# A change to a kernel

A Trainium2 kernel in raw Bass. Each change is traced through the code before it is run; then its result is given, and at the end why.

## The inputs

From the reference program:

~~~python
kernel_name = 'mk_xattn_ffn_d1_seqx_r8_4c5127'
~~~

The reference program's inputs, by name, type and shape:

~~~text
x: float32 [32, 64, 256]
ctx_2048: float32 [32, 64, 256]
L0_xattn_ln_w: float32 [256]
L0_xattn_ln_b: float32 [256]
L0_xattn_wq: float32 [2048, 256]
L0_xattn_wq_scale: float32 []
L0_xattn_q_in_scale: float32 [256]
L0_xattn_wqx: float32 [2048, 256]
L0_xattn_wqx_scale: float32 []
L0_xattn_qx_in_scale: float32 [256]
L0_xattn_wk: float32 [1024, 256]
L0_xattn_wk_scale: float32 []
L0_xattn_k_in_scale: float32 [256]
L0_xattn_wv: float32 [1024, 256]
L0_xattn_wv_scale: float32 []
L0_xattn_v_in_scale: float32 [256]
L0_xattn_w_kv_x: float32 [2048, 256]
L0_xattn_qln_w: float32 [128]
L0_xattn_qln_b: float32 [128]
L0_xattn_kln_w: float32 [128]
L0_xattn_kln_b: float32 [128]
L0_xattn_qxln_w: float32 [128]
L0_xattn_qxln_b: float32 [128]
L0_xattn_kxln_w: float32 [128]
L0_xattn_kxln_b: float32 [128]
L0_xattn_wproj: float32 [256, 4096]
L0_xattn_proj_w_scale: float32 []
L0_xattn_proj_in_scale: float32 []
L0_xattn_proj_smooth: float32 [4096]
L0_ffn_router_w: float32 [256, 8]
L0_ffn_w1: float32 [8, 256, 1024]
L0_ffn_w2: float32 [8, 512, 256]
L0_ffn_w_gate: float32 [256, 1024]
L0_ffn_w_up: float32 [256, 1024]
L0_ffn_w_down: float32 [1024, 256]
~~~

## The kernel

This version passes the check below. Parts that the changes do not touch are left out, as marked.

~~~python
from contextlib import ExitStack
import concourse.bass as bass
from concourse import mybir
F32 = mybir.dt.float32
F16 = mybir.dt.float16
BF16 = mybir.dt.bfloat16
U16 = mybir.dt.uint16
U32 = mybir.dt.uint32
I32 = mybir.dt.int32
ALU = mybir.AluOpType
ACT = mybir.ActivationFunctionType
AX = mybir.AxisListType
RADD = bass.bass_isa.ReduceOp.add
RMAX = bass.bass_isa.ReduceOp.max
P = 128
B, S, H = 32, 64, 256
T = B * S
NT = T // P
KT = H // P
D = 128
NH, G = 16, 8
HPG = NH // G
BANK = 512
HC = BANK // D
# ... lines 25 to 27 left out
NG = 2 * (NK + NQ + NV)
KP = 2 * NH
EPS = 1e-5
SCALE = float(D) ** -0.5
FP8_MAX = 448.0
DOWN = 2.0 ** -8
MAGIC = 1.5 * 2.0 ** 30
EXPONENT = 0x7F800000
E, F, SF = 8, 512, 1024
FK = F // P
ET = (2 * T + E * (P - 1)) // P
TURN = 4
CODE = TURN + 2
NJ = 3 + 2 * E
XS = 2.0 ** 8
WTOP = 2.0 ** 12
CA = 2.0 ** -2
AC = CA / (WTOP * XS)
# ... lines 46 to 59 stand in the diff
        def bank(name, stack=top):
            return stack.enter_context(nc.psum_tensor(name, [P, BANK], F32))
        def sem(name):
            return top.enter_context(nc.semaphore(name))
        x_sb = sb("x_sb", [P, NT, H], F32)
        col = sb("col", [P, NCOL], F32)
        ident = sb("ident", [P, P], F32)
        epsc = sb("epsc", [P, 1], F32)
        neghalf = sb("neghalf", [P, NT], F32)
        ident16 = sb("ident16", [P, P], F16)
        xbuf = nc.dram_tensor("xbuf", [ET * P, 2 * H], F16, kind="Internal").ap()
        ybuf = nc.dram_tensor("ybuf", [2 * T + ET * P, H], F32, kind="Internal").ap()
        home = nc.dram_tensor("home", [P * ET, 1], I32, kind="Internal").ap()
        st3 = sb("st3", [P, NT, 6], F32)
        mv3 = sb("mv3", [P, NT, 2], F32)
        ve3 = sb("ve3", [P, NT], F32)
        rs3 = sb("rs3", [P, NT], F32)
        EARLY = 12
        def moments(dve, tiles):
            for t in tiles:
                dve.bn_aggr(mv3[:, t, :], st3[:, t, :]).then_inc(s["mv3_done"], 1)
        def rstd3(pool, n, tiles):
            a, b = tiles.start, tiles.stop
            pool.wait_ge(s["mv3_done"], b)
            pool.tensor_scalar(ve3[:, a:b], mv3[:, a:b, 1], EPS, None, ALU.add).then_inc(s["ve3"], 1)
# ... lines 85 to 91 stand in the diff
        ctxl = sb("ctxl", [P, KT, T], F16, attn)
        wproj = sb("wproj", [P, KP, H], F16, attn)
        unit = sb("unit", [P, 5], F32, attn)
        unit2 = sb("unit2", [P, 5], F32, attn)
# ... lines 96 to 104 stand in the diff
                 "iota_done a_done ones_set before_set mv3_done n3_done xT_done t3_done router_done both_done "
                 "rank_done xl_done gap_done egap_done route_step st3_done xn_done xnh_done scattered wl_done "
# ... lines 107 to 113 stand in the diff
            if not (isinstance(count, int) and count <= 0):
                eng.wait_ge(s[name], count)
        def flat(ap):
            return ap.rearrange("p a b -> p (a b)")
        def row(ap, i):
# ... lines 119 to 140 stand in the diff
            unit1 = sb("unit1", [P, 5], F32, ph)
# ... lines 142 to 305 stand in the diff
                dve.wait_ge(s["small_done"], 3)
# ... lines 307 to 316 stand in the diff
                dve.wait_ge(s["sinv_done"], 1)
                for j in range(4):
                    dve.tensor_scalar(snorm[:, j, :], ins[:, j, :], sinv[:, j:j + 1], None, ALU.mult)\
                        .then_inc(s["small_done"], 1)
                dve.wait_ge(s["small_done"], 11)
                dve.tensor_scalar(unit[:, 0:4], unit1[:, 0:4], 1 / DOWN, None, ALU.mult)
# ... lines 323 to 415 stand in the diff
            ssq = sb("ssq", [P, 2, NN, HC], F32, ph)
            var = sb("var", [P, 2, NN, HC], F32, ph)
            vareps = sb("vareps", [P, 2, NN, HC], F32, ph)
            root = sb("root", [P, 2, NN, HC], F32, ph)
            rstd = sb("rstd", [P, 2, NN, HC], F32, ph)
            nrm = sb("nrm", [P, NN, BANK], F32, ph)
            kT = sb("kT", [P, 2, GU, P], F32, ph)
            qT = sb("qT", [P, 2, GU * 2, HPG * S], F32, ph)
            v = sb("v", [P, 4, GU, D], F32, ph)
            prob = sb("prob", [P, 2, GU * 2, S], F32, ph)
            mx = sb("mx", [P, 2, GU * 2], F32, ph)
            sm = sb("sm", [P, 2, GU * 2], F32, ph)
            rc = sb("rc", [P, 2, GU * 2], F32, ph)
            probT = sb("probT", [P, 2, GU, P], F32, ph)
            cat16 = sb("cat16", [P, GU * HPG, P], BF16, ph)
            catq = sb("catq", [P, 2, GU * HPG, P], F16, ph)
            zero = sb("zero", [P, 2 * H], F16, ph)
            b_pj = [bank(f"b_pj{n}", ph) for n in range(2)]
            b_tr = bank("b_tr", ph)
# ... lines 435 to 439 left out
            def wide(ap, n):
                return ap.unsqueeze(2).to_broadcast([P, ap.shape[1], n])
# ... lines 442 to 457 left out
            def _(sp):
                sp.wait_ge(s["zero_set"], 1)
                with sp.Fori(0, ET) as t:
                    sp.dma_start(xbuf[bass.ts(t, P), :], zero[:, :]).then_inc(s["xbuf_zero"], 16)
                sp.wait_ge(s["xbuf_zero"], 16 * ET)
            def pe_project(c):
                def step(pe, i, r):
                    n, kind, u = 4 * (4 * i + r) + c, r // 2, r % 2
                    after(pe, "raw_done", n - 1)
                    o = b_pj[c % 2][:, :]
                    at = (8 * kind + (u, 2 + 2 * u, 3 + 2 * u, 6 + u)[c]) * BANK
# ... lines 469 to 479 left out
            def pe_transpose(c):
                def step(pe, i, r):
# ... lines 482 to 491 left out
                    last.then_inc(s["t_done"], 1)
                return step
            def pe_scores(pe, i, r):
                N = 4 * i + r
# ... lines 496 to 502 left out
            def pe_probT(pe, i, r):
                N = 4 * i + r
# ... lines 505 to 509 left out
            def pe_values(pe, i, r):
                N = 4 * i + r
# ... lines 512 to 528 left out
            def act_raw(c):
                def step(act, i, r):
                    N = 4 * i + r
                    act.wait_ge(s["proj_done"], 4 * N + c + 1)
                    bk = b_pj[c % 2][:, :]
                    if c < NN:
                        m = NN * N + c
                        after(act, "ssq_done", m - 1)
                        act.activation(sq[:, (r * NN + c) % 2, :], bk, ACT.Square).then_inc(s["sq_done"], 1)
                        after(act, "norm_done", m - 2 * NN + 1)
                        act.activation(raw[:, r % 2, c, :], bk, ACT.Copy).then_inc(s["raw_done"], 1)
                    else:
                        after(act, "pv_done", N - 3)
                        dst = flat(v[:, r, :, :])
                        j = JV if r < 2 else 4
                        act.activation(dst, bk, ACT.Copy, scale=unit[:, j:j + 1]).then_inc(s["raw_done"], 1)
                return step
            def act_tev(c):
                def step(act, i, r):
                    N, kind = 4 * i + r, r // 2
# ... lines 549 to 551 left out
                    dst = kT[:, r % 2, :, :] if c == 0 else qT[:, r % 2, (c - 1) * 4:c * 4, :]
                    at = C_HLN + 2 * ((HLN_K if c == 0 else HLN_Q) + kind)
                    act.activation(flat(dst), b_tr[:, :], ACT.Identity, scale=col[:, at:at + 1],
                                   bias=col[:, at + 1:at + 2]).then_inc(s["tev_done"], 1)
# ... lines 556 to 560 left out
            def act_ptev(act, i, r):
                N = 4 * i + r
# ... lines 563 to 565 left out
            def dve_squares(c):
                def step(dve, i, r):
# ... lines 568 to 570 left out
                    dve.tensor_reduce(ssq[:, r % 2, c, :], sq[:, (r * NN + c) % 2, :].rearrange("p (a b) -> p a b", b=D),
                                      axis=AX.X, op=ALU.add).then_inc(s["ssq_done"], 1)
                return step
            def dve_norm(c):
                def step(dve, i, r):
                    N = 4 * i + r
# ... lines 577 to 584 left out
            def dve_max(dve, i, r):
                N = 4 * i + r
# ... lines 587 to 589 left out
            def dve_sub(dve, i, r):
                N = 4 * i + r
# ... lines 592 to 606 left out
            def dve_cat(dve, i, r):
                N = 4 * i + r
# ... lines 609 to 616 left out
            def dve_clip(dve, i, r):
                N = 4 * i + r
# ... lines 619 to 622 left out
            def dve_round(dve, i, r):
                dst = flat(catq[:, r % 2, :, :]).bitcast(U16)
# ... lines 625 to 637 left out
            def pool_rstd(q):
                def step(pool, i, r):
                    N, kind = 4 * i + r, r // 2
# ... lines 641 to 693 left out
        with ExitStack() as ph:
# ... lines 695 to 709 left out
            ones = w2l[:, E - 1, :].bitcast(F32)[:, 3 * P:4 * P]
# ... lines 711 to 723 left out
            base = sb("base", [P, E], F32, ph)
# ... lines 725 to 838 left out
            def dve_low(dve, job):
                j, n, size, high, low = job
# ... lines 841 to 843 left out
            def act_square(act, job):
                j, n, size, high, low = job
# ... lines 846 to 848 left out
            def act_high(act, job):
                j, n, size, high, low = job
# ... lines 851 to 909 left out
            def _(act):
# ... lines 911 to 938 left out
                def high(act, g, f):
                    n = NF * g + f
                    act.wait_ge(s["a_done"], n + 1)
                    after(act, "ys_done", n - AB + 1)
                    act.activation(ah[f % AB][:, :], a32[f % 2][:, :], ACT.Copy).then_inc(s["ah_done"], 1)
                run_slots3(act, [(0, gate), (0, weights), (0, high)])
            @block.vector
            def _(dve):
# ... lines 947 to 952 left out
                def norm3(g):
# ... lines 954 to 957 left out
                    for t in range(4):
                        at = 4 * g + t
# ... lines 960 to 963 left out
                for g in range(NGT):
# ... lines 965 to 967 left out
                    for k in range(KT):
                        at = slice(g * BANK, (g + 1) * BANK)
# ... lines 970 to 1066 left out
                def low(dve, g, f):
                    n = NF * g + f
                    dve.wait_ge(s["ah_done"], n + 1)
                    dve.scalar_tensor_tensor(al[f % AB][:, :], a32[f % 2][:, :], 1.0, ah[f % AB][:, :],
                                             ALU.mult, ALU.subtract).then_inc(s["al_done"], 1)
# ... lines 1072 to 1077 left out
                def scale(dve, g, f):
# ... lines 1079 to 1093 left out
        with ExitStack() as ph:
# ... lines 1095 to 1152 left out
            def _(pe):
# ... lines 1154 to 1160 left out
                def first(t, n, e):
                    pe.wait_ge(s["gl_done"], t + 1)
                    after(pe, "ea_done", t - 1)
                    for k in range(KT):
                        for m, (xx, w) in enumerate(((gh, w1h), (gh, w1l), (gl, w1h))):
                            for c, o in enumerate((b_g[n], b_u[n])):
                                at = k * 2 * F + c * F
# ... lines 1168 to 1178 left out
                def second(t, n, e):
                    pe.wait_ge(s["aTl_done"], t + 1)
                    after(pe, "ysb_done", t)
                    for c in range(FK):
                        for m, (a, w) in enumerate(((aTh, w2h), (aTh, w2l), (aTl, w2h))):
                            last = pe.matmul(b_y[:, 0:H], a[n][:, c * P:(c + 1) * P],
                                             w[:, bass.ds(e, 1), c * H:(c + 1) * H].rearrange("p a b -> p (a b)"),
                                             start=(c == 0 and m == 0), stop=(c == FK - 1 and m == 2))
                    last.then_inc(s["ey_done"], 1)
# ... lines 1188 to 1195 left out
                def turn(q, t0, slots):
                    es = experts(q, min(slots + 2, ET - t0) if isinstance(t0, int) else CODE)
                    for n in range(slots):
                        t = t0 + n
                        if exists(t + 2):
                            first(t + 2, n % 2, es[n + 2])
                        if exists(t + 3):
                            gather_T(t + 3, (n + 1) % 2, (n + 3) % TURN)
                        second(t, n % 2, es[n])
                        if exists(t + 1):
                            product_T(t + 1, (n + 1) % 2)
# ... lines 1207 to 1217 left out
            def _(act):
                def high(t, n):
                    act.wait_ge(s["gT_done"], t + 1)
                    after(act, "eh_done", t - 1)
                    act.activation(gh[n][:, :], b_x[:, 0, 0:H], ACT.Copy).then_inc(s["gh_done"], 1)
# ... lines 1223 to 1226 left out
                def split(t, n):
                    act.wait_ge(s["ea_done"], t + 1)
                    after(act, "aT_done", t - 1)
                    act.activation(ah[n][:, :], a32[n][:, :], ACT.Copy).then_inc(s["eah_done"], 1)
                def high_T(t, n):
                    act.wait_ge(s["aT_done"], t + 1)
                    after(act, "ey_done", t - 1)
                    act.activation(aTh[n][:, :], b_a[:, 0, :], ACT.Copy).then_inc(s["aTh_done"], 1)
# ... lines 1235 to 1259 left out
            def _(dve):
# ... lines 1261 to 1265 left out
                dve.tensor_reduce(up1[:, :], tmp[:, :, :], axis=AX.X, op=ALU.add).then_inc(s["unit_step"], 1)
                dve.tensor_reduce(up2[:, :], tmp2[:, :, :], axis=AX.X, op=ALU.add).then_inc(s["unit_step"], 1)
# ... lines 1268 to 1276 left out
                def low(t, n):
                    dve.wait_ge(s["gh_done"], t + 1)
                    dve.tensor_copy(gl[n][:, :], b_x[:, 0, H:2 * H]).then_inc(s["gl_done"], 1)
# ... lines 1280 to 1284 left out
                def split(t, n):
                    dve.wait_ge(s["eah_done"], t + 1)
                    dve.scalar_tensor_tensor(al[n][:, :], a32[n][:, :], 1.0, ah[n][:, :], ALU.mult, ALU.subtract)\
                        .then_inc(s["eal_done"], 1)
# ... lines 1289 to 1309 left out
        with ExitStack() as ph:
# ... lines 1311 to 1320 left out
            def _(dve):
                for c in range(NT // CT):
                    dve.wait_ge(back_in[c], 16)
                    for t in range(c * CT, (c + 1) * CT):
                        dve.scalar_tensor_tensor(back[:, t, 0, :], back[:, t, 0, :], score[:, 0, t:t + 1], x_sb[:, t, :],
                                                 ALU.mult, ALU.add).then_inc(s["sum_a"], 1)
                    for t in range(c * CT, (c + 1) * CT):
                        dve.wait_ge(s["sum_a"], t + 1)
                        dve.scalar_tensor_tensor(x_sb[:, t, :], back[:, t, 1, :], score[:, 1, t:t + 1], back[:, t, 0, :],
                                                 ALU.mult, ALU.add).then_inc(s["sum_b"], 1)
            @block.scalar
            def _(act):
                for c in range(NT // CT):
                    act.wait_ge(s["sum_b"], CT * (c + 1))
                    act.dma_start(out_t[:, c * CT:(c + 1) * CT, :], x_sb[:, c * CT:(c + 1) * CT, :])\
                        .then_inc(s["out_done"], 16)
                act.wait_ge(s["out_done"], 16 * (NT // CT))
def kernel(**inputs):
    import numpy as np
    import concourse.bacc as bacc
    from concourse.bass_utils import run_bass_kernel_spmd as run
    def tr(a):
        return np.ascontiguousarray(np.asarray(a).T)
    def columns(name):
        return np.asarray(inputs[name]).reshape(-1, P).T
    def scalar(name):
        return np.broadcast_to(np.asarray(inputs[name]).reshape(1, 1), (P, 1))
    a = "L0_xattn_"
    cols = [columns(a + "ln_w"), columns(a + "ln_b")]
    cols += [columns(a + n + "_in_scale") for n in ("q", "qx", "k", "v")]
    for n in ("qln", "qxln", "kln", "kxln"):
        cols += [columns(a + n + "_w"), columns(a + n + "_b")]
    cols += [columns(a + "proj_smooth")]
# ... lines 1354 to 1373 stand in the diff
~~~

## The check

Each version is built for the chip and then run in the instruction-level simulator with its race detector on. The run must end, and the outputs must be finite and agree with the reference within bounds. A version can fail by a data race, a semaphore race, a deadlock, NaN or inf, wrong values, a read of memory that it has not written, or a refusal by the build. The simulator fills memory that was never written with NaN and refuses most reads of bytes that still belong to an earlier tile. The race detector takes semaphore waits and drains, with what follows from them, as order. Queue order serves between TensorE's matmuls and transposes, except in the row-tile case below; on another engine it does not order a compute instruction's write after an earlier compute instruction's read, whatever the distance. It also counts as data races, when nothing orders them, two engines on one PSUM bank and 32-partition quadrant, reads included; two matmuls from different row tiles of one tiling mode into one bank and quadrant; and two Pool instructions in which different Q7 cores both read or both write the same 16 partitions, the cores being counted from each operand's start partition. A wait on an engine's compute instruction covers its earlier compute instructions. Most reads of SBUF or PSUM bytes last written under another tensor's name are refused, padding included.

## Change 1, to the kernel above

~~~diff
--- before.py
+++ after.py
@@ -46,14 +46,15 @@
 YU = 1 / (CA * WTOP)
 CTOP = 2.0 ** 13
 TINY = 2.0 ** -60
+ROOT_UP = 2.0 ** 64
 C_LNW, C_LNB, C_INS, C_HLN, C_SMOOTH, C_WS, C_PROJ = 0, 2, 4, 12, 20, 52, 56
 NCOL = 58
 JQ, JQX, JK, JV = 0, 1, 2, 3
 HLN_Q, HLN_QX, HLN_K, HLN_KX = 0, 1, 2, 3
-def build(nc, x, ctxT, cols, w_all, wkvx, wprojT,
+def build(nc, x, ctxT, cols, w_all, wprojT,
           router, w1, w2, w_gate, w_up, w_down, out):
-    x_t = x.rearrange("(n p) d -> p n d", p=P)
-    out_t = out.rearrange("(n p) d -> p n d", p=P)
+    x_t = x.rearrange("p (n d) -> p n d", d=H)
+    out_t = out.rearrange("p (n d) -> p n d", d=H)
     with ExitStack() as top:
         def sb(name, shape, dt, stack=top):
             return stack.enter_context(nc.sbuf_tensor(name, shape, dt))
@@ -85,7 +86,8 @@
             pool.wait_ge(s["ve3"], n + 1)
             pool.tensor_tensor(rs3[:, a:b], ve3[:, a:b], neghalf[:, a:b], ALU.pow).then_inc(s["rs3"], 1)
         attn = top.enter_context(ExitStack())
-        xq = [sb(f"xq{j}", [P, KT, T], F16, attn) for j in range(4)]
+        xq_all = sb("xq", [P, KT, 4, T], F16, attn)
+        xq = [xq_all[:, :, j, :] for j in range(4)]
         w_hi = sb("w_hi", [P, KT, NG * BANK], F16, attn)
         w_lo = sb("w_lo", [P, KT, NG * BANK], F16, attn)
         ctxh = sb("ctxh", [P, KT, T], F16, attn)
@@ -96,9 +98,9 @@
         rsm = sb("rsm", [P, KP], F32, attn)
         cout = sb("cout", [P, 1], F32, attn)
         names = ("spare_done spare_set goes_in xg_in aT_done aTh_done aTl_done wst_in1 wst_in0 cscaled w16_in0 "
-                 "w16_in1 w16_in2 w16_in3 w32_in0 w32_in1 mats16 wproj_in cols_in wc_done consts ctx_in smax_done "
-                 "sall_done wst_free sqtwo_done sqall_done norm2_done y_done q16_done xq_done wlo_done whi_done "
-                 "small_done st_done t_done spow_done sinv_done wscale_done sq3_done n2_done tr_done ctx_step "
+                 "w16_in1 w16_in2 w16_in3 w32_in0 w32_in1 w32_in2 w32_in3 mats16 wproj_in cols_in wc_done consts ctx_in "
+                 "y_done q16_done xq_done wlo_done whi_done "
+                 "small_done st_done t_done ssum_done stot_done sstep sinv_done wsq4_done csum_done ctot_done wscale_done n2_done tr_done ctx_step "
                  "ctxh_done xh_done lnt_done raw_done proj_done norm_done tev_done sub_done sc_done pn_done "
                  "ptev_done pt_done cev_done pv_done catq_done x1_done po_done ssq_done sq_done exp_done rs_done "
                  "mx_done sum_done rc_done clip_done pool_var pool_ve pool_pw ve3 rs3 rw_in zero_set xbuf_zero "
@@ -107,7 +109,7 @@
                  "apow_done upow_done ainv_done wsc_done wh_done al_done x2_done us_done sg_done ah_done ys_done "
                  "gu_done ysb_done gT_done y_out gl_done ea_done eh_done eal_done ey_done gh_done esg_done "
                  "eah_done units_done unit_step sum_a sum_b out_done counts_read ctx_2048 pos_done wroot_done "
-                 "wsq_done wtop_done x ln_step mv_done rstd_done wsw_in0 wsw_in1 x_in0 x_in1 x_in2 x_in3").split()
+                 "wsq_done wtop_done x ln_step mv_done rstd_done x_in0 x_in1 x_in2 x_in3").split()
         s = {n: sem(n) for n in names}
         back_in = [sem(f"back_in{c}") for c in range(NT // 2)]
         def after(eng, name, count):
@@ -119,22 +121,20 @@
             return flat(ap[:, bass.ds(i, 1), :])
         with ExitStack() as ph:
             cmat = sb("cmat", [P, P], F32, ph)
-            half_c = sb("half_c", [P, 2], F32, ph)
+            ones = sb("ones", [P, P], F32, ph)
             cmat16 = sb("cmat16", [P, P], F16, ph)
             w16 = [sb(f"w16_{m}", [P, HC, H], F16, ph) for m in range(4)]
+            w32 = [sb(f"w32_{n}", [P, HC, H], F32, ph) for n in range(4)]
             cstage = sb("cstage", [P, KT * T], F32, ph)
-            wstage = [sb(f"wstage{n}", [P, 8 * H], F32, ph) for n in range(2)]
-            w32 = [w[:, 0:HC * H].rearrange("p (h i) -> p h i", i=H) for w in wstage]
             n2 = sb("n2", [P, 4, H], F32, ph)
             lnT = sb("lnT", [P, KT, BANK], F32, ph)
-            y16 = sb("y16", [P, 4, BANK], BF16, ph)
+            y16 = sb("y16", [P, 2, 4, BANK], BF16, ph)
             mv = sb("mv", [P, NT, 2], F32, ph)
-            ln = {n: sb(f"ln_{n}", [P, NT], F32, ph) for n in ("ve1", "r1", "vr", "vrr", "ve2", "r2")}
+            var12 = sb("var12", [P, NT], F32, ph)
             rstd12 = sb("rstd12", [P, NT], F32, ph)
-            smax = sb("smax", [P, 4], F32, ph)
-            sall = sb("sall", [P, 4], F32, ph)
-            spow = sb("spow", [P, 4], F32, ph)
-            sinv = sb("sinv", [P, 4], F32, ph)
+            inssq = sb("inssq", [P, 4, KT], F32, ph)
+            ssum = sb("ssum", [P, 4], F32, ph)
+            half4, shift4, root4, spow, sinv = (sb(n, [P, 4], F32, ph) for n in ("half4", "shift4", "root4", "spow", "sinv"))
             snorm = sb("snorm", [P, 4, KT], F32, ph)
             rin = sb("rin", [P, 4, KT], F32, ph)
             rinr = sb("rinr", [P, 4, KT], F32, ph)
@@ -142,164 +142,77 @@
             rsmr = sb("rsmr", [P, KP], F32, ph)
             cout1 = sb("cout1", [P, 1], F32, ph)
             wscale = sb("wscale", [P, KT, NG], F32, ph)
-            sqsum = sb("sqsum", [P, 3], F32, ph)
-            sqtwo = sb("sqtwo", [P, 2], F32, ph)
-            sqall = sb("sqall", [P, 2], F32, ph)
-            norm = sb("norm", [P, 2], F32, ph)
-            npow = sb("npow", [P, 2], F32, ph)
-            npow1 = sb("npow1", [P, 2], F32, ph)
-            ninv = sb("ninv", [P, 2], F32, ph)
-            nsc = sb("nsc", [P, 2], F32, ph)
+            sqsum = sb("sqsum", [P, 5], F32, ph)
+            csum = sb("csum", [P, 2], F32, ph)
+            half2, shift2, root2, npow, ninv, nsc = (sb(n, [P, 2], F32, ph)
+                                                     for n in ("half2", "shift2", "root2", "npow", "ninv", "nsc"))
             tr = [bank(f"tr{n}", ph) for n in range(KT)]
             b_w = [[bank(f"b_w{n}{k}", ph) for k in range(KT)] for n in range(2)]
+            b_sum = bank("b_sum", ph)
             block = ph.enter_context(nc.Block())
             NGRP = NT // 4
-            XQ = NT // 4
             def group_of(g, m):
                 return 8 * (g // 2) + ((g % 2) if m == 0 else 6 + g % 2 if m == 3 else 1 + 2 * (g % 2) + m)
-            def wide_weights(kind, m):
-                return kind == 1 and m in (0, 3)
+            def wide(g, m):
+                return g >= 2 and m in (0, 3)
+            def wide_index(g, m):
+                return 2 * (g - 2) + m // 3
             def group_rows(g, m):
-                return w_all[bass.ds(group_of(g, m) * HC * D, HC * D), :].rearrange("(h d) i -> d h i", d=D)
-            def turns(eng, turn, between, ahead=None, second=None):
-                if ahead is None:
-                    with eng.Fori(0, NGRP // 2) as g:
-                        turn(g, 0)
-                else:
-                    turn(0, 0, ahead)
-                    if second is not None:
-                        second()
-                    turn(1, 0)
-                between()
-                with eng.Fori(NGRP // 2, NGRP) as g:
-                    turn(g, 1)
+                return w_all[group_of(g, m), :, :].rearrange("d (h i) -> d h i", i=H)
             @block.sync
             def _(sp):
                 sp.dma_start(col[:, :], cols).then_inc(s["cols_in"], 16)
                 for c in range(4):
-                    sp.dma_start(x_sb[:, c * XQ:(c + 1) * XQ, :], x_t[:, c * XQ:(c + 1) * XQ, :]).then_inc(s[f"x_in{c}"], 16)
+                    sp.dma_start(x_sb[:, 4 * c:4 * c + 4, :], x_t[:, 4 * c:4 * c + 4, :]).then_inc(s[f"x_in{c}"], 16)
                 sp.wait_ge(s["w16_in1"], 16)
                 sp.dma_start(cstage[:, :].rearrange("p (k t) -> p k t", k=KT), ctxT.rearrange("(k p) t -> p k t", p=P))\
                     .then_inc(s["ctx_in"], 16)
-                wk = wkvx.rearrange("(n p) i -> p n i", p=P)
-                for n in range(2):
-                    sp.dma_start(wstage[n][:, :].rearrange("p (n i) -> p n i", i=H), wk[:, 8 * n:8 * n + 8, :])\
-                        .then_inc(s[f"wsw_in{n}"], 16)
-                for n, m in enumerate((0, 3)):
-                    sp.wait_ge(s["wst_free"], n + 1)
-                    sp.dma_start(w32[n][:, :, :], group_rows(2, m)).then_inc(s[f"w32_in{n}"], 16)
-                for n, m in enumerate((0, 3)):
-                    sp.wait_ge(s["wc_done"], 4 * 2 + m + 1)
-                    sp.dma_start(w32[n][:, :, :], group_rows(3, m)).then_inc(s[f"w32_in{n}"], 16)
+                for g in (2, 3):
+                    for m in (0, 3):
+                        n = wide_index(g, m)
+                        sp.dma_start(w32[n][:, :, :], group_rows(g, m)).then_inc(s[f"w32_in{n}"], 16)
             @block.gpsimd
             def _(pool):
-                pool.memset(epsc[:, :], EPS)
-                pool.memset(half_c[:, :], 0.5)
-                pool.memset(neghalf[:, :], -0.5)
+                pool.memset(ident[:, :], 0.0).then_inc(s["consts"], 1)
                 pool.memset(cmat[:, :], -1.0 / D)
-                pool.memset(ident[:, :], 0.0).then_inc(s["consts"], 1)
                 pool.wait_ge(s["consts"], 1)
                 pool.affine_select(out=ident[:, :], in_=ident[:, :], compare_op=ALU.not_equal, fill=1.0, base=0,
                                    pattern=[[-1, P]], channel_multiplier=1)
                 pool.affine_select(out=cmat[:, :], in_=cmat[:, :], compare_op=ALU.not_equal, fill=1.0 - 1.0 / D, base=0,
                                    pattern=[[-1, P]], channel_multiplier=1).then_inc(s["consts"], 1)
+                pool.memset(ones[:, :], 1.0)
+                pool.memset(epsc[:, :], EPS)
+                pool.memset(neghalf[:, :], -0.5).then_inc(s["consts"], 1)
                 def load16(g, m):
                     pool.dma_start(w16[m][:, :, :], group_rows(g, m)).then_inc(s[f"w16_in{m}"], 16)
                 for m in range(4):
                     load16(0, m)
-                pool.wait_ge(s["smax_done"], 1)
-                pool.partition_all_reduce(sall[:, :], smax[:, :], P, RMAX).then_inc(s["sall_done"], 1)
-                links = [0]
-                def chain(ins):
-                    links[0] += 1
-                    ins.then_inc(s["ln_step"], 1)
-                    pool.wait_ge(s["ln_step"], links[0])
-                pool.wait_ge(s["mv_done"], NT)
-                chain(pool.tensor_scalar(ln["ve1"][:, :], mv[:, :, 1], EPS, None, ALU.add))
-                chain(pool.tensor_tensor(ln["r1"][:, :], ln["ve1"][:, :], neghalf[:, :], ALU.pow))
-                chain(pool.tensor_tensor(ln["vr"][:, :], mv[:, :, 1], ln["r1"][:, :], ALU.mult))
-                chain(pool.tensor_tensor(ln["vrr"][:, :], ln["vr"][:, :], ln["r1"][:, :], ALU.mult))
-                chain(pool.tensor_scalar(ln["ve2"][:, :], ln["vrr"][:, :], EPS, None, ALU.add))
-                chain(pool.tensor_tensor(ln["r2"][:, :], ln["ve2"][:, :], neghalf[:, :], ALU.pow))
-                pool.tensor_tensor(rstd12[:, :], ln["r1"][:, :], ln["r2"][:, :], ALU.mult).then_inc(s["rstd_done"], 1)
-                def load_turn(g):
+                pool.wait_ge(s["consts"], 3)
+                for c in range(NGRP):
+                    at = slice(4 * c, 4 * c + 4)
+                    pool.wait_ge(s["mv_done"], 4 * c + 4)
+                    pool.tensor_scalar(var12[:, at], mv[:, at, 1], 1.0 + EPS, EPS * EPS, ALU.mult, ALU.add)\
+                        .then_inc(s["ln_step"], 1)
+                    pool.wait_ge(s["ln_step"], c + 1)
+                    pool.tensor_tensor(rstd12[:, at], var12[:, at], neghalf[:, at], ALU.pow).then_inc(s["rstd_done"], 1)
+                for g in range(1, NGRP):
                     for m in range(4):
-                        if not wide_weights(g // 2, m):
+                        if not wide(g, m):
                             pool.wait_ge(s["wc_done"], 4 * (g - 1) + m + 1)
                             load16(g, m)
-                load_turn(1)
-                pool.wait_ge(s["sqtwo_done"], 1)
-                pool.partition_all_reduce(sqall[:, :], sqtwo[:, :], P, RADD).then_inc(s["sqall_done"], 1)
-                pool.wait_ge(s["sqall_done"], 1)
-                pool.tensor_tensor(norm[:, :], sqall[:, :], half_c[:, :], ALU.pow).then_inc(s["norm2_done"], 1)
-                for g in range(2, NGRP):
-                    load_turn(g)
-                pool.dma_start(wproj[:, :, :], wprojT.rearrange("(k p) n -> p k n", p=P)).then_inc(s["wproj_in"], 16)
-                pool.wait_ge(s["ctxh_done"], 1)
-                pool.tensor_tensor(cstage[:, :], cstage[:, :], nsc[:, 1:2].to_broadcast([P, KT * T]), ALU.mult)\
-                    .then_inc(s["cscaled"], 1)
-                pool.wait_ge(s["cscaled"], 1)
-                pool.tensor_tensor(flat(ctxl[:, :, :]), cstage[:, :], flat(ctxh[:, :, :]), ALU.subtract)
+                pool.dma_start(wproj[:, :, :], wprojT.rearrange("p (k n) -> p k n", n=H)).then_inc(s["wproj_in"], 16)
                 pool.wait_ge(s["wproj_in"], 16)
-            def dve_turn(dve, g, k):
-                for j in range(4):
-                    n = 8 * g + 4 * k + j
-                    dst = xq[j][:, k, bass.ts(g, BANK)]
-                    dve.wait_ge(s["y_done"], n + 1)
-                    dve.tensor_scalar(dst, y16[:, j, :], FP8_MAX * DOWN, -FP8_MAX * DOWN, ALU.min, ALU.max)\
-                        .then_inc(s["q16_done"], 1)
-                for j in range(4):
-                    n = 8 * g + 4 * k + j
-                    dst = xq[j][:, k, bass.ts(g, BANK)].bitcast(U16)
-                    dve.wait_ge(s["q16_done"], n + 5)
-                    dve.tensor_scalar(dst, dst, MAGIC, MAGIC, ALU.add, ALU.subtract).then_inc(s["xq_done"], 1)
-            def pe_group(pe, g, kind, m):
-                n = m % 2
-                if wide_weights(kind, m):
-                    w, mat = w32[m // 3], (ident if m == 3 else cmat)
-                    pe.wait_ge(s[f"w32_in{m // 3}"], 16 * g - 16)
-                else:
-                    w, mat = w16[m], (ident16 if m == 3 else cmat16)
-                    pe.wait_ge(s[f"w16_in{m}"], 16 * g + 16)
-                pe.wait_ge(s["wlo_done"], 4 * g + m + 1)
-                for k in range(KT):
-                    for hd in range(HC):
-                        last = pe.matmul(b_w[n][k][:, hd * D:(hd + 1) * D], w[:, hd, k * P:(k + 1) * P], mat[:, :],
-                                         start=True, stop=True)
-                last.then_inc(s["wc_done"], 1)
-            def act_group(act, g, m):
-                gi = group_of(g, m)
-                act.wait_ge(s["wc_done"], 4 * g + m + 1)
-                for k in range(KT):
-                    last = act.activation(w_hi[:, k, bass.ts(gi, BANK)], b_w[m % 2][k][:, :], ACT.Copy,
-                                          scale=wscale[:, k, bass.ds(gi, 1)])
-                last.then_inc(s["whi_done"], 1)
-            def dve_group(dve, g, m):
-                gi = group_of(g, m)
-                dve.wait_ge(s["whi_done"], 4 * g + m + 1)
-                for k in range(KT):
-                    last = dve.scalar_tensor_tensor(w_lo[:, k, bass.ts(gi, BANK)], b_w[m % 2][k][:, :],
-                                                    wscale[:, k, bass.ds(gi, 1)], w_hi[:, k, bass.ts(gi, BANK)],
-                                                    ALU.mult, ALU.subtract)
-                last.then_inc(s["wlo_done"], 1)
             @block.vector
             def _(dve):
-                dve.sem_inc(s["wlo_done"], 2)
-                dve.sem_inc(s["q16_done"], 4)
                 dve.wait_ge(s["consts"], 2)
                 dve.tensor_copy(cmat16[:, :], cmat[:, :]).then_inc(s["mats16"], 1)
                 dve.tensor_copy(ident16[:, :], ident[:, :]).then_inc(s["mats16"], 1)
-                for c in range(4):
-                    dve.wait_ge(s[f"x_in{c}"], 16)
-                    for t in range(c * XQ, (c + 1) * XQ):
-                        dve.bn_stats(st3[:, t, :], x_sb[:, t, :]).then_inc(s["st_done"], 1)
-                for t in range(NT):
-                    dve.wait_ge(s["st_done"], t + 1)
-                    dve.bn_aggr(mv[:, t, :], st3[:, t, :]).then_inc(s["mv_done"], 1)
                 dve.wait_ge(s["cols_in"], 16)
                 ins = col[:, C_INS:C_INS + 8].rearrange("p (j k) -> p j k", k=KT)
-                dve.tensor_reduce(smax[:, :], ins, axis=AX.X, op=ALU.max).then_inc(s["smax_done"], 1)
+                dve.tensor_tensor(inssq[:, :, :], ins, ins, ALU.mult).then_inc(s["ssum_done"], 1)
                 dve.reciprocal(rinr[:, :, :], ins).then_inc(s["small_done"], 1)
+                dve.wait_ge(s["ssum_done"], 1)
+                dve.tensor_reduce(ssum[:, :], inssq[:, :, :], axis=AX.X, op=ALU.add).then_inc(s["ssum_done"], 1)
                 dve.reciprocal(rsmr[:, :], col[:, C_SMOOTH:C_SMOOTH + KP]).then_inc(s["small_done"], 1)
                 dve.tensor_tensor(cout1[:, :], col[:, C_PROJ:C_PROJ + 1], col[:, C_PROJ + 1:C_PROJ + 2], ALU.mult)\
                     .then_inc(s["small_done"], 1)
@@ -307,10 +220,17 @@
                 dve.tensor_scalar(rin[:, :, :], rinr[:, :, :], DOWN, None, ALU.mult).then_inc(s["small_done"], 1)
                 dve.tensor_scalar(rsm[:, :], rsmr[:, :], DOWN, None, ALU.mult).then_inc(s["small_done"], 1)
                 dve.tensor_scalar(cout[:, :], cout1[:, :], 1 / DOWN, None, ALU.mult).then_inc(s["small_done"], 1)
-                dve.wait_ge(s["sall_done"], 1)
-                dve.tensor_scalar(spow[:, :].bitcast(U32), sall[:, :].bitcast(U32), EXPONENT, None, ALU.bitwise_and)\
-                    .then_inc(s["spow_done"], 1)
-                dve.wait_ge(s["spow_done"], 1)
+                dve.wait_ge(s["stot_done"], 1)
+                dve.tensor_scalar(half4[:, :], b_sum[:, 0:4], 0.5, None, ALU.mult).then_inc(s["sstep"], 1)
+                dve.wait_ge(s["sstep"], 1)
+                dve.tensor_scalar(shift4[:, :].bitcast(U32), half4[:, :].bitcast(U32), 1, None, ALU.logical_shift_right)\
+                    .then_inc(s["sstep"], 1)
+                dve.wait_ge(s["sstep"], 2)
+                dve.tensor_scalar(root4[:, :].bitcast(U32), shift4[:, :].bitcast(U32), EXPONENT, None, ALU.bitwise_and)\
+                    .then_inc(s["sstep"], 1)
+                dve.wait_ge(s["sstep"], 3)
+                dve.tensor_scalar(spow[:, :], root4[:, :], ROOT_UP, None, ALU.mult).then_inc(s["sstep"], 1)
+                dve.wait_ge(s["sstep"], 4)
                 dve.reciprocal(sinv[:, :], spow[:, :]).then_inc(s["sinv_done"], 1)
                 dve.tensor_tensor(unit1[:, 0:4], spow[:, :], col[:, C_WS:C_WS + 4], ALU.mult)\
                     .then_inc(s["small_done"], 1)
@@ -323,93 +243,164 @@
                 for a, b, j in ((0, 2, JK), (2, 6, JQ), (6, 8, JV), (10, 14, JQX)):
                     last = dve.tensor_copy(wscale[:, :, a:b], snorm[:, j, :].unsqueeze(2).to_broadcast([P, KT, b - a]))
                 last.then_inc(s["wscale_done"], 1)
-                dve.wait_ge(s["wscale_done"], 1)
-                def turn(g, kind, ahead=None):
-                    if ahead is not None:
-                        dve_group(dve, g, 0)
-                        dve_group(dve, g, 1)
-                        ahead()
-                    dve.wait_ge(s["lnt_done"], 2 * g + 2)
+                def statistics(c):
+                    dve.wait_ge(s[f"x_in{c}"], 16)
+                    for t in range(4 * c, 4 * c + 4):
+                        dve.bn_stats(st3[:, t, :], x_sb[:, t, :]).then_inc(s["st_done"], 1)
+                    for t in range(4 * c, 4 * c + 4):
+                        dve.wait_ge(s["st_done"], t + 1)
+                        dve.bn_aggr(mv[:, t, :], st3[:, t, :]).then_inc(s["mv_done"], 1)
+                def normalize(g):
+                    dve.wait_ge(s["rstd_done"], g + 1)
+                    after(dve, "tr_done", 2 * g)
                     for t in range(4):
                         at = 4 * g + t
-                        dve.tensor_scalar(n2[:, t, :], row(x_sb, at), mv[:, bass.ds(at, 1), 0],
-                                          rstd12[:, bass.ds(at, 1)], ALU.subtract, ALU.mult).then_inc(s["n2_done"], 1)
+                        dve.tensor_scalar(n2[:, t, :], x_sb[:, at, :], mv[:, at:at + 1, 0], rstd12[:, at:at + 1],
+                                          ALU.subtract, ALU.mult).then_inc(s["n2_done"], 1)
+                def low(g, m):
+                    gi = group_of(g, m)
+                    dve.wait_ge(s["whi_done"], 4 * g + m + 1)
                     for k in range(KT):
-                        if k or ahead is None:
-                            dve_group(dve, g, 2 * k)
-                            dve_group(dve, g, 2 * k + 1)
-                        dve_turn(dve, g, k)
-                def between():
-                    dve.wait_ge(s["norm2_done"], 1)
-                    dve.tensor_scalar(npow1[:, :].bitcast(U32), norm[:, :].bitcast(U32), EXPONENT, None, ALU.bitwise_and)\
+                        last = dve.scalar_tensor_tensor(w_lo[:, k, bass.ts(gi, BANK)], b_w[m % 2][k][:, :],
+                                                        wscale[:, k, bass.ds(gi, 1)], w_hi[:, k, bass.ts(gi, BANK)],
+                                                        ALU.mult, ALU.subtract)
+                    last.then_inc(s["wlo_done"], 1)
+                def quantize(g, k):
+                    n = 2 * g + k
+                    dst = xq_all[:, k, :, bass.ts(g, BANK)]
+                    dve.wait_ge(s["y_done"], 4 * n + 4)
+                    dve.tensor_scalar(dst, y16[:, k, :, :], FP8_MAX * DOWN, -FP8_MAX * DOWN, ALU.min, ALU.max)\
+                        .then_inc(s["q16_done"], 1)
+                    dve.wait_ge(s["q16_done"], n + 1)
+                    bits = dst.bitcast(U16)
+                    dve.tensor_scalar(bits, bits, MAGIC, MAGIC, ALU.add, ALU.subtract).then_inc(s["xq_done"], 1)
+                def context_scale():
+                    dve.wait_ge(s["wsq4_done"], 5)
+                    dve.tensor_reduce(csum[:, 0:1], sqsum[:, 0:4], axis=AX.X, op=ALU.add)
+                    dve.tensor_copy(csum[:, 1:2], sqsum[:, 4:5]).then_inc(s["csum_done"], 1)
+                def context_scale_end():
+                    dve.wait_ge(s["ctot_done"], 1)
+                    dve.tensor_scalar(half2[:, :], b_sum[:, 4:6], 0.5, TINY * TINY, ALU.mult, ALU.max).then_inc(s["ctx_step"], 1)
+                    dve.wait_ge(s["ctx_step"], 1)
+                    dve.tensor_scalar(shift2[:, :].bitcast(U32), half2[:, :].bitcast(U32), 1, None, ALU.logical_shift_right)\
                         .then_inc(s["ctx_step"], 1)
-                    dve.wait_ge(s["ctx_step"], 1)
-                    dve.tensor_scalar(npow[:, :], npow1[:, :], TINY, None, ALU.max).then_inc(s["ctx_step"], 1)
                     dve.wait_ge(s["ctx_step"], 2)
+                    dve.tensor_scalar(root2[:, :].bitcast(U32), shift2[:, :].bitcast(U32), EXPONENT, None, ALU.bitwise_and)\
+                        .then_inc(s["ctx_step"], 1)
+                    dve.wait_ge(s["ctx_step"], 3)
+                    dve.tensor_scalar(npow[:, :], root2[:, :], ROOT_UP, None, ALU.mult).then_inc(s["ctx_step"], 1)
+                    dve.wait_ge(s["ctx_step"], 4)
                     dve.reciprocal(ninv[:, :], npow[:, :]).then_inc(s["ctx_step"], 1)
-                    dve.wait_ge(s["ctx_step"], 3)
-                    dve.tensor_scalar(nsc[:, :], ninv[:, :], CTOP, None, ALU.mult).then_inc(s["ctx_step"], 1)
                     dve.scalar_tensor_tensor(unit[:, 4:5], npow[:, 0:1], 1 / (CTOP * CTOP), npow[:, 1:2], ALU.mult, ALU.mult)\
                         .then_inc(s["ctx_step"], 1)
-                    dve.wait_ge(s["ctx_step"], 5)
+                    dve.wait_ge(s["ctx_step"], 6)
+                    dve.tensor_scalar(nsc[:, :], ninv[:, :], CTOP, None, ALU.mult).then_inc(s["ctx_step"], 1)
+                    dve.wait_ge(s["ctx_step"], 7)
                     for a in (8, 14):
                         dve.tensor_copy(wscale[:, :, a:a + 2], nsc[:, 0:1].unsqueeze(2).to_broadcast([P, KT, 2]))
                     dve.scalar_tensor_tensor(unit2[:, :], unit[:, :], 1 / D, unit[:, :], ALU.mult, ALU.mult)\
                         .then_inc(s["wscale_done"], 1)
-                    dve.wait_ge(s["wscale_done"], 2)
-                turns(dve, turn, between, lambda: dve.wait_ge(s["rstd_done"], 1))
+                statistics(0)
+                statistics(1)
+                normalize(0)
+                statistics(2)
+                statistics(3)
+                for g in range(NGRP):
+                    low(g, 0)
+                    low(g, 1)
+                    if g + 1 < NGRP:
+                        normalize(g + 1)
+                    quantize(g, 0)
+                    low(g, 2)
+                    low(g, 3)
+                    if g == 0:
+                        context_scale()
+                        context_scale_end()
+                    quantize(g, 1)
+                    if g == 2:
+                        dve.wait_ge(s["ctxh_done"], 1)
+                        dve.scalar_tensor_tensor(flat(ctxl[:, :, :]), cstage[:, :], nsc[:, 1:2], flat(ctxh[:, :, :]),
+                                                 ALU.mult, ALU.subtract)
             @block.tensor
             def _(pe):
-                pe.wait_ge(s["consts"], 2)
-                pe.wait_ge(s["mats16"], 2)
-                def turn(g, kind):
-                    pe_group(pe, g, kind, 0)
-                    pe_group(pe, g, kind, 1)
+                def group(g, m):
+                    if wide(g, m):
+                        n = wide_index(g, m)
+                        w, mat = w32[n], (ident if m == 3 else cmat)
+                        pe.wait_ge(s[f"w32_in{n}"], 16)
+                    else:
+                        w, mat = w16[m], (ident16 if m == 3 else cmat16)
+                        pe.wait_ge(s[f"w16_in{m}"], 16 * g + 16)
+                    after(pe, "wlo_done", 4 * g + m - 1)
+                    for k in range(KT):
+                        for hd in range(HC):
+                            last = pe.matmul(b_w[m % 2][k][:, hd * D:(hd + 1) * D], w[:, hd, k * P:(k + 1) * P], mat[:, :],
+                                             start=True, stop=True)
+                    last.then_inc(s["wc_done"], 1)
+                def transposes(g):
                     pe.wait_ge(s["n2_done"], 4 * g + 4)
                     for k in range(KT):
-                        pe.wait_ge(s["lnt_done"], 2 * g + k + 1)
+                        after(pe, "lnt_done", 2 * (g - 1) + k + 1)
                         for t in range(4):
                             last = pe.transpose(tr[k][:, t * P:(t + 1) * P], n2[:, t, k * P:(k + 1) * P], ident[:, :])
                         last.then_inc(s["tr_done"], 1)
-                    pe_group(pe, g, kind, 2)
-                    pe_group(pe, g, kind, 3)
-                turns(pe, turn, lambda: None)
+                pe.wait_ge(s["consts"], 3)
+                pe.wait_ge(s["ssum_done"], 2)
+                pe.matmul(b_sum[:, 0:4], ones[:, :], ssum[:, :], start=True, stop=True).then_inc(s["stot_done"], 1)
+                pe.wait_ge(s["mats16"], 2)
+                for g in range(NGRP):
+                    group(g, 0)
+                    group(g, 1)
+                    transposes(g)
+                    group(g, 2)
+                    group(g, 3)
+                    if g == 0:
+                        pe.wait_ge(s["csum_done"], 1)
+                        pe.matmul(b_sum[:, 4:6], ones[:, :], csum[:, :], start=True, stop=True).then_inc(s["ctot_done"], 1)
             @block.scalar
             def _(act):
-                act.sem_inc(s["lnt_done"], 2)
-                def norm_ctx():
+                def squares():
                     act.wait_ge(s["ctx_in"], 16)
-                    act.activation(flat(ctxh[:, :, :]).bitcast(BF16), cstage[:, :], ACT.Square, accum_out=sqsum[:, 2:3])\
-                        .then_inc(s["sq3_done"], 1)
-                def norm_weights():
-                    for n in range(2):
-                        act.wait_ge(s[f"wsw_in{n}"], 16)
-                        act.activation(flat(ctxl[:, :, :]).bitcast(BF16)[:, n * 8 * H:(n + 1) * 8 * H], wstage[n][:, :], ACT.Square,
-                                       accum_out=sqsum[:, n:n + 1]).then_inc(s["wst_free"], 1)
-                    act.wait_ge(s["wst_free"], 2)
-                    act.wait_ge(s["sq3_done"], 1)
-                    act.activation(sqtwo[:, 0:1], sqsum[:, 0:1], ACT.Identity, bias=sqsum[:, 1:2])
-                    act.activation(sqtwo[:, 1:2], sqsum[:, 2:3], ACT.Copy).then_inc(s["sqtwo_done"], 1)
+                    act.activation(flat(ctxh[:, :, :]).bitcast(BF16), cstage[:, :], ACT.Square, accum_out=sqsum[:, 4:5])\
+                        .then_inc(s["wsq4_done"], 1)
+                    for n in range(4):
+                        act.wait_ge(s[f"w32_in{n}"], 16)
+                        act.activation(flat(ctxl[:, :, :]).bitcast(BF16)[:, n * HC * H:(n + 1) * HC * H],
+                                       w32[n][:, :, :].rearrange("p h i -> p (h i)"), ACT.Square,
+                                       accum_out=sqsum[:, n:n + 1]).then_inc(s["wsq4_done"], 1)
+                def high(g, m):
+                    gi = group_of(g, m)
+                    act.wait_ge(s["wc_done"], 4 * g + m + 1)
+                    for k in range(KT):
+                        last = act.activation(w_hi[:, k, bass.ts(gi, BANK)], b_w[m % 2][k][:, :], ACT.Copy,
+                                              scale=wscale[:, k, bass.ds(gi, 1)])
+                    last.then_inc(s["whi_done"], 1)
+                def quantized(g, k):
+                    n = 2 * g + k
+                    act.wait_ge(s["tr_done"], n + 1)
+                    act.activation(lnT[:, k, :], tr[k][:, :], ACT.Identity, scale=col[:, C_LNW + k:C_LNW + k + 1],
+                                   bias=col[:, C_LNB + k:C_LNB + k + 1]).then_inc(s["lnt_done"], 1)
+                    act.wait_ge(s["lnt_done"], n + 1)
+                    after(act, "q16_done", n - 1)
+                    for j in range(4):
+                        act.activation(y16[:, k, j, :], lnT[:, k, :], ACT.Copy, scale=rin[:, j, k:k + 1])\
+                            .then_inc(s["y_done"], 1)
                 act.wait_ge(s["wscale_done"], 1)
-                def turn(g, kind, ahead=None):
-                    for k in range(KT):
-                        act_group(act, g, 2 * k)
-                        act_group(act, g, 2 * k + 1)
-                        if k == 0 and ahead is not None:
-                            ahead()
-                        act.wait_ge(s["tr_done"], 2 * g + k + 1)
-                        act.activation(lnT[:, k, :], tr[k][:, :], ACT.Identity, scale=col[:, C_LNW + k:C_LNW + k + 1],
-                                       bias=col[:, C_LNB + k:C_LNB + k + 1]).then_inc(s["lnt_done"], 1)
-                        act.wait_ge(s["lnt_done"], 2 * g + k + 3)
-                        for j in range(4):
-                            act.wait_ge(s["q16_done"], 8 * g + 4 * k + j + 1)
-                            act.activation(y16[:, j, :], lnT[:, k, :], ACT.Copy, scale=rin[:, j, k:k + 1])\
-                                .then_inc(s["y_done"], 1)
-                def between():
-                    act.wait_ge(s["wscale_done"], 2)
-                    act.activation(flat(ctxh[:, :, :]), cstage[:, :], ACT.Copy, scale=nsc[:, 1:2])\
-                        .then_inc(s["ctxh_done"], 1)
-                turns(act, turn, between, norm_ctx, norm_weights)
+                for g in range(NGRP):
+                    if g == 2:
+                        act.wait_ge(s["wscale_done"], 2)
+                    high(g, 0)
+                    high(g, 1)
+                    quantized(g, 0)
+                    high(g, 2)
+                    high(g, 3)
+                    if g == 0:
+                        squares()
+                    quantized(g, 1)
+                    if g == 1:
+                        act.wait_ge(s["wscale_done"], 2)
+                        act.activation(flat(ctxh[:, :, :]), cstage[:, :], ACT.Copy, scale=nsc[:, 1:2])\
+                            .then_inc(s["ctxh_done"], 1)
         with ExitStack() as ph:
             raw = sb("raw", [P, 2, NN, BANK], F32, ph)
             sq = sb("sq", [P, 2, BANK], F32, ph)
@@ -1354,20 +1345,21 @@
     cols += [scalar(a + n + "_scale") for n in ("wq", "wqx", "wk", "wv")]
     cols += [scalar(a + "proj_in_scale"), scalar(a + "proj_w_scale")]
     kvx = np.asarray(inputs[a + "w_kv_x"])
+    w_all = np.concatenate([np.asarray(inputs[a + n]) for n in ("wk", "wq", "wv")]
+                           + [kvx[:G * D], np.asarray(inputs[a + "wqx"]), kvx[G * D:]])
     arrays = {
-        "x": np.ascontiguousarray(inputs["x"]).reshape(T, H),
+        "x": np.ascontiguousarray(np.asarray(inputs["x"]).reshape(NT, P, H).transpose(1, 0, 2)).reshape(P, NT * H),
         "ctxT": tr(np.asarray(inputs["ctx_2048"]).reshape(T, H)),
         "cols": np.ascontiguousarray(np.concatenate(cols, axis=1)),
-        "w_all": np.concatenate([np.asarray(inputs[a + n]) for n in ("wk", "wq", "wv")]
-                                + [kvx[:G * D], np.asarray(inputs[a + "wqx"]), kvx[G * D:]]),
-        "wkvx": np.ascontiguousarray(kvx), "wprojT": tr(inputs[a + "wproj"]),
+        "w_all": np.ascontiguousarray(w_all.reshape(-1, HC, D, H).transpose(0, 2, 1, 3)).reshape(-1, D, HC * H),
+        "wprojT": np.ascontiguousarray(tr(inputs[a + "wproj"]).reshape(KP, P, H).transpose(1, 0, 2)).reshape(P, KP * H),
     }
     for n in ("router_w", "w1", "w2", "w_gate", "w_up", "w_down"):
         arrays[n] = np.ascontiguousarray(inputs["L0_ffn_" + n])
     nc = bacc.Bacc("TRN2", target_bir_lowering=False, num_devices=1)
     args = [nc.dram_tensor(f"in_{n}", v.shape, mybir.dt.from_np(v.dtype), kind="ExternalInput").ap()
             for n, v in arrays.items()]
-    out = nc.dram_tensor("out_0", (T, H), F32, kind="ExternalOutput").ap()
+    out = nc.dram_tensor("out_0", (P, NT * H), F32, kind="ExternalOutput").ap()
     build(nc, *args, out)
     r = run(nc, [{f"in_{n}": v for n, v in arrays.items()}], core_ids=[0])
-    return r.results[0]["out_0"].reshape(B, S, H)
+    return np.ascontiguousarray(r.results[0]["out_0"].reshape(P, NT, H).transpose(1, 0, 2)).reshape(B, S, H)
~~~

### Trace

1. Hunks in order.
- Constants and signature: `ROOT_UP` is added, `wkvx` is dropped, and `x_t`/`out_t` become `p (n d)` views.
- `xq_all` is one F16 tensor [P, KT, 4, T], with four views of it.
- Semaphores: ten names are removed and eight added (`w32_in2`, `w32_in3`, `ssum_done`, `stot_done`, `sstep`, `wsq4_done`, `csum_done`, `ctot_done`).
- Phase buffers: `ones` is added, `w32` becomes four tensors, `wstage` goes, `y16` gains a factor of 2, and new small tensors and bank `b_sum` appear.
- Sync: the w32 loads lose their waits.
- Pool: the constants are reordered, rstd is per group, and the all-reduces and the context low part are gone.
- DVE, PE and ACT: loops are unrolled, `ones` matmuls do the sums, and a bit-shift gives the square root.
- Host: layouts of x, w_all, wprojT and out change.

2. Space. PSUM holds tr (2), b_w (4) and b_sum (1), which is 7 of 8 banks. SBUF swaps 16 KiB of `wstage` for 16 KiB of `w32`; `y16` adds 4 KiB and `ones` 512 B. The total cannot be formed from the printed lines.

3. Pool constants. The new order is `pool.memset(ident[:, :], 0.0).then_inc(s["consts"], 1)`, then `pool.memset(cmat[:, :], -1.0 / D)` with no increment, then `pool.wait_ge(s["consts"], 1)`, affine_select on ident, and affine_select on cmat. Before the change the ident memset with the increment came last, so the wait at 1 covered the cmat memset too. Now `consts` = 1 means only that the ident memset is complete. Does anything else order the cmat memset before the in-place affine_select of cmat? Between them stand one wait, already met by an earlier instruction, and one affine_select on another tensor. The next increment sits on the cmat affine_select itself. No semaphore therefore orders the write of cmat's 512 bytes per partition against the read and rewrite of them.

4. Could queue order close that? The stated rule takes waits and drains as order and lets queue order serve TensorE. The Trainium skill's GPSIMD page says that completion of a Pool instruction gates only what waits on its semaphore and does not hold back the next one, although each core works through its own share in order. Both instructions start at partition 0 and use the same cores, so silicon would probably be right. A detector that goes by waits still sees a write and a dependent access with no order. The intervening affine_select gives distance but no edge. This stays open as a finding.

5. Later constants. `ones`, `epsc` and `neghalf` are set and the last increments to 3. PE waits for 3 before using `ones`, and Pool waits for 3 before `pow` with `neghalf`. DVE waits for 2 before copying cmat. These hold.

6. Scale root. The sum of ins squared goes through `ssum_done` 1 and 2, then the PE matmul and `stot_done`. For tot/2 with biased exponent E, the shift and mask give 2^((E>>1)-127), and `ROOT_UP` brings it to 2^((E>>1)-63), the power of two at or below sqrt(tot). For tot = 16: E = 130, E>>1 = 65, result 4. The context norm equals the old masked norm. The inverse of `spow` and `unit1` use the same power, so it cancels. `sstep` 1 to 4 separates each dependent pair.

7. Layer-norm rstd. The old product gives 1/sqrt(v + e(v+e)), which is (v(1+e)+e²)^-0.5; `var12` matches. At c = 0 Pool waits `mv_done` 4, and DVE `normalize(0)` waits `rstd_done` 1. DVE issues statistics 0 and 1 first, so there is no cycle.

8. Weight groups. PE `group(g, m)` waits wlo at 4g+m-1: group (0,2) waits 1, (1,0) waits 3, (3,3) waits 14. Each count is the low part that last read the same `b_w` pair. ACT waits `wc_done` and DVE waits `whi_done`, so a bank has one user at a time. w16 loads for g ≥ 1 wait for wc; w16_1 reaches 64 at g = 3, as PE asks.

9. Context sum at g = 0. ACT does high(0,3), then five squares to `wsq4_done` 5. DVE low(0,3) precedes `context_scale`. PE group(0,3) precedes its `csum_done` wait. The w32 loads wait on nothing but the earlier sync wait for w16_in1, so no cycle forms. The second write to `b_sum` follows the DVE read of columns 0:4 through `csum_done`. `ctx_step` runs 1 to 7 and each self-wait matches.

10. Transposes and lnT. `normalize(g+1)` waits `tr_done` 2g+2 before rewriting `n2`; transposes(g) needs only n2 and lnt of group g-1. Is ACT's rewrite of `lnT[:, k, :]` ordered after its own earlier reads? For k = 0, DVE quantize(g-1,0) waits y, low(g-1,2) raises wlo to 4g-1, PE group(g,0) waits it, and ACT high(g,0) waits wc. For k = 1 the route runs through low(g,0) and group(g,2). Both close.

11. y16 and xq. ACT waits q16 at n-1, so n = 2 waits 1 and n = 7 waits 6, covering the reader of the same half. DVE waits n+1 before rounding in place. The ACT scratch writes in ctxh and ctxl precede their real writes through `wsq4_done` and `wscale_done`/`ctxh_done`. `wscale` for groups 8, 9, 14 and 15 is behind `wscale_done` 2.

12. Host layouts. w_all becomes [16, D, HC·H], read as d by (h i); x, wproj and out round-trip by matching transposes.

13. Weighing. Arithmetic, counts and layouts agree. The one gap is the cmat memset issued after the increment that its reader waits on, and it is met at the start on every schedule. The forecast is a data race on cmat. The doubt is whether the detector accepts one intervening Pool instruction between a write and a later read.

Verdict before the run: it fails with a data race (chance of passing: 36 in 100).

### Result

The version failed with a data race.

~~~text
RaceCondition: Single-core race (core 0)
READ(cmat) without proper synchronization with prior op WRITE(cmat) which is Pool instruction #6, but this READ is only synchronized with Pool instructions through #5.
Prior Instruction I-66 :  PL Memset out=[dt.float32@cmat_set:[[128, 128], [1, 128]]] mode=Const constant=3154116608 
Current Instruction I-71 :  PL TensorScalarAffineSelect out=[dt.float32@cmat_set:[[128, 128], [1, 128]]] in=[R[Pool_val_1065222144_72], dt.float32@cmat_set:[[128, 128], [1, 128]]] base=0 pattern=[[-1, 128]] channel_multiplier=1 compare_op=AluOpType.not_equal fill_value=nan  update:S[consts]++1
~~~

## Trying a fix

Step 3 found it: Pool write #6 is I-66, the `cmat` memset; the unsynchronized read is I-71, the `cmat` affine_select, covered only through #5, the `ident` memset that carries `consts`. The increment must follow both memsets; swapping them keeps every count.

~~~diff
--- before.py
+++ after.py
@@ -174,6 +174,6 @@
             @block.gpsimd
             def _(pool):
+                pool.memset(cmat[:, :], -1.0 / D)
                 pool.memset(ident[:, :], 0.0).then_inc(s["consts"], 1)
-                pool.memset(cmat[:, :], -1.0 / D)
                 pool.wait_ge(s["consts"], 1)
                 pool.affine_select(out=ident[:, :], in_=ident[:, :], compare_op=ALU.not_equal, fill=1.0, base=0,
~~~

With the `ident` memset last, the wait for `consts` at 1 covers both memsets, so both affine_selects are ordered. The totals 1, 2 and 3 and the space stay as they were, and no wait moves. The later memsets already end in an increment that covers them. The remaining risk is a second fault behind this early stop, in the unrolled loops or left-out lines; steps 8 to 11 found their counts in order. Chance of passing: 84 in 100.

The patched version passed the check.

The run confirms that the swap orders the `cmat` memset before the affine_select on it, and shows no second fault behind the early stop. The patch cures the fault by issue order under the same wait; it adds no wait or count and gives up only the new order of two memsets. It confirms nothing of a chip, on which the patched version was not run.

## Why change 1 failed

The deciding rule comes from the check's text: a wait on an engine's compute instruction covers its earlier compute instructions. A memset issued after the increment is not among them, and Pool's queue order did not stand in for the missing edge. Before change 1 the incrementing `ident` memset came after the `cmat` memset, so the same wait covered both.

On a chip, harm is unsettled: both instructions use whole-tensor operands starting at partition 0, so each core reads only partitions it wrote itself. The GPSIMD page names the stale read for partitions that a different core wrote, and says a core starts the next instruction after finishing its share, but does not say when that share's writes are visible to its own reads.

The trace in hindsight. Step 3 decided it, and step 4 rightly kept it open against queue order. The result settles the doubt at the end of step 13: one intervening affine_select on `ident` gives no order. Step 4's "silicon would probably be right" was not tested. Step 2 left the SBUF total open, and the patched version's pass shows that it fits.

To carry over. When an engine's writes are reordered around a `then_inc`, check that each buffer whose read relies on the matching wait is written at or before the incrementing instruction; a write issued after it is not covered by that wait and needs an order of its own, such as a later increment and wait or a drain.
